# Pacing the indirect row gathers on the GpSimd queue in the edge loop of a GNN layer

A Trainium2 kernel in raw Bass, reviewed for correctness before it was run.

## The reference

~~~python
import numpy as np
import jax
import jax.numpy as jnp
def _softmax(x, axis=-1):
    return jax.nn.softmax(x, axis=axis)
def _gelu(x):
    return jax.nn.gelu(x, approximate=True)
def _silu(x):
    return jax.nn.silu(x)
def _sigmoid(x):
    return jax.nn.sigmoid(x)
def _layernorm(x, axis=-1, eps=1e-05):
    m = jnp.mean(x, axis=axis, keepdims=True)
    v = jnp.var(x, axis=axis, keepdims=True)
    return (x - m) / jnp.sqrt(v + eps)
def _scatter_add(tgt, idx, src, axis=0):
    return tgt.at[idx].add(src)
def _segment_sum(src, seg, n):
    return jax.ops.segment_sum(src, seg, n)
kernel_name = 'mk_gnn_preln_d1_gnn_r8_89997f'
def setup_inputs(seed: int=0):
    np.random.seed(seed)
    _w = jnp.asarray
    def _rec_inputs():
        import jax
        import jax.numpy as jnp
        _gk = jax.random.key(seed)
        x = -0.0009044 + 1 * jax.random.normal(jax.random.fold_in(_gk, 1), (12500, 32), jnp.float32)
        _s = jax.random.randint(jax.random.fold_in(_gk, 2), (200000,), 0, 12500, jnp.int32)
        _d = jax.random.randint(jax.random.fold_in(_gk, 3), (200000,), 0, 12500, jnp.int32)
        _loop = jnp.arange(12500, dtype=jnp.int32)
        src = jnp.concatenate([_s, _d, _loop])
        dst = jnp.concatenate([_d, _s, _loop])
        _o = jnp.argsort(dst, stable=True)
        src = src[_o]
        dst = dst[_o]
        edge_attr_32 = 0.000196303 + 1.00016 * jax.random.normal(jax.random.fold_in(_gk, 11), (412500, 32), jnp.float32)
        return (x, src, dst, edge_attr_32)
    x, src, dst, edge_attr_32 = _rec_inputs()
    def _L0_gnn_setup():
        import jax, jax.numpy as jnp
        import numpy as np
        N_NODES = 6250
        N_EDGES = 100000
        X_DIM = 32
        E_DIM = 32
        HID = 64
        OUT = 32
        key = jax.random.key(seed)
        ks = jax.random.split(key, 6)
        x = jax.random.normal(ks[0], (N_NODES, X_DIM), dtype=jnp.float32)
        edge_index = jax.random.randint(ks[1], (2, N_EDGES), 0, N_NODES, dtype=jnp.int64)
        edge_attr = jax.random.normal(ks[2], (N_EDGES, E_DIM), dtype=jnp.float32)
        in_dim = 2 * X_DIM + E_DIM
        W1 = jax.random.normal(ks[3], (in_dim, HID), dtype=jnp.float32) * (1.0 / np.sqrt(in_dim))
        b1 = jnp.zeros((HID,), dtype=jnp.float32)
        W2 = jax.random.normal(ks[4], (HID, OUT), dtype=jnp.float32) * (1.0 / np.sqrt(HID))
        b2 = jnp.zeros((OUT,), dtype=jnp.float32)
        return {'x': x, 'edge_index': edge_index, 'edge_attr': edge_attr, 'W1': W1, 'b1': b1, 'W2': W2, 'b2': b2}
    _L0_gnn_all = _L0_gnn_setup()
    _L0_gnn_in = {k: v for k, v in _L0_gnn_all.items() if k in ('W1', 'b1', 'W2', 'b2')}
    del _L0_gnn_all
    return {'x': x, 'src': src, 'dst': dst, 'edge_attr_32': edge_attr_32, 'L0_gnn_W1': _L0_gnn_in['W1'], 'L0_gnn_b1': _L0_gnn_in['b1'], 'L0_gnn_W2': _L0_gnn_in['W2'], 'L0_gnn_b2': _L0_gnn_in['b2']}
def reference(x, src, dst, edge_attr_32, L0_gnn_W1, L0_gnn_b1, L0_gnn_W2, L0_gnn_b2):
    import jax
    import jax.numpy as jnp
    def _L0_gnn_ref(x, edge_index, edge_attr, W1, b1, W2, b2):
        import jax, jax.numpy as jnp
        import numpy as np
        N_NODES = 6250
        N_EDGES = 100000
        X_DIM = 32
        E_DIM = 32
        HID = 64
        OUT = 32
        num_nodes = x.shape[0]
        rol, col = (edge_index[0], edge_index[1])
        e_feat = jnp.concatenate([x[rol], x[col], edge_attr], axis=-1)
        h = jax.nn.relu(e_feat @ W1 + b1)
        v = h @ W2 + b2
        x_cand = jax.ops.segment_max(v, col, num_segments=num_nodes)
        return jnp.maximum(x_cand, x[:, -v.shape[-1]:])
    edge_index = jnp.stack([src, dst])
    h = jnp.maximum(_layernorm(x, axis=-1), 0.0)
    x = x + _L0_gnn_ref(h, edge_index, edge_attr_32, L0_gnn_W1, L0_gnn_b1, L0_gnn_W2, L0_gnn_b2)
    return x
_drawn_inputs = setup_inputs
def setup_inputs(seed=0):
    import zlib
    import numpy as np
    out = dict(_drawn_inputs(seed))
    spreads = {'L0_gnn_b1': (0.0, 0.1), 'L0_gnn_b2': (0.0, 0.1)}
    factors = {}
    for name, (base, spread) in spreads.items():
        noise = np.random.default_rng([zlib.crc32(name.encode()), seed]).standard_normal(out[name].shape)
        drawn = base * np.exp(spread * noise) if base else spread * noise
        out[name] = jnp.asarray(drawn.astype(out[name].dtype))
    for name, factor in factors.items():
        out[name] = (out[name] * factor).astype(out[name].dtype)
    return out
~~~

## The kernel before

This version passed the check below.

Parts that the change does not touch are left out, as marked.

~~~python
from contextlib import ExitStack
import concourse.bass as bass
from concourse import mybir
F32 = mybir.dt.float32
F32R = mybir.dt.float32r
BF16 = mybir.dt.bfloat16
I32 = mybir.dt.int32
U32 = mybir.dt.uint32
ALU = mybir.AluOpType
ACT = mybir.ActivationFunctionType
AX = mybir.AxisListType
P = 128
Q = 4
COLS = 8
CE = P * COLS
RING = 8
FOUR = RING // 2
UNROLL = 2 * RING
TWO = 2
UP = UNROLL // TWO
IDX = 4 * RING
PRE = 5
GK = COLS - 1
SA = 14
SG = 7
ROUND = 1.5 * 2 ** 23
WIN = 64
ANY = P * Q
OUT_PART = 28
EPS = 1e-5
def gnn_layer(nc, x, src, dst, edge_attr, W1, b1, W2, b2, src_cols, dst_first, attr_rows, sel_rows, sel_cols, out):
    N, D = x.shape
    E = src.shape[0]
    HID = W1.shape[1]
    C = -(-E // CE)
    LAST = E - CE
    T = -(-N // P)
    TAIL = N - (T - 1) * P
    TG = -(-T // Q)
    NB = -(-C // P)
    NP_ROWS = T * P + WIN
    assert D == 32 and HID == 64 and W2.shape[1] == D and C % TWO == 1
    FULLP = N // T
    REST = N - FULLP * T
    assert FULLP < P and T == SA * SG
    CPAD = sel_rows.shape[0]
    SN = SA * D
    h_dram = nc.dram_tensor("h_rows", (N, D), F32, kind="Internal").ap()
    term_dram = nc.dram_tensor("term_rows", (NP_ROWS + 1, 2 * HID), F32, kind="Internal").ap()
    term_blocks = bass.AP(term_dram.tensor, 0, [[HID, 2], [2 * HID, NP_ROWS], [1, 2 * HID]])
    loc_dram = nc.dram_tensor("loc_rows", (2, C, ANY), BF16, kind="Internal").ap()
    keep_dram = nc.dram_tensor("keep_rows", (Q, C, 2 * P), BF16, kind="Internal").ap()
    key_dram = nc.dram_tensor("key_rows", (CPAD, P), F32, kind="Internal").ap()
# ... lines 54 to 56 left out
    with ctx:
        def sb(name, shape, dt=F32):
            return ctx.enter_context(nc.sbuf_tensor(name, shape, dt))
        def pb(name, shape=(P, 4 * P)):
            return ctx.enter_context(nc.psum_tensor(name, list(shape), F32))
        def sem(name):
            return ctx.enter_context(nc.semaphore(name))
        best = sb("best", [P, NP_ROWS])
        h_win = sb("h_win", [P, Q * TG, D])
        x_even = sb("x_even", [P, T, D])
        dst_rows = sb("dst_rows", [P, NB, CE], I32)
        firsts = sb("firsts", [1, C], I32)
        feat = sb("feat", [P, UNROLL, COLS, D])
        idx = sb("idx", [P, IDX, COLS], I32)
        end_all = sb("end_all", [P, C, COLS], BF16)
        ident_half = sb("ident_half", [P, P], BF16)
        term_ring = sb("term_ring", [P, RING, P])
        table = [sb(f"table{n}", [P, SG, SN], F32R) for n in range(2)]
        key_hot = sb("key_hot", [P, 2, SG, TWO * P], F32R)
        key_stage = sb("key_stage", [P, NB, P])
        key_src = sb("key_src", [P, NB, P], I32)
        off_src = sb("off_src", [P, CPAD], I32)
        off_key = sb("off_key", [P, CPAD])
        offset = sb("offset", [P, CPAD])
        sel_tmp = sb("sel_tmp", [P, SN])
        key_i = sb("key_i", [P, SG], I32)
        off_i = sb("off_i", [P, SA], I32)
        off_place = sb("off_place", [P, SA])
        edge_hot = sb("edge_hot", [P, 2, 4 * P])
        end_hot = sb("end_hot", [P, 2, COLS, WIN], F32R)
        feat_t = sb("feat_t", [P, RING, 4 * P])
        hidden = sb("hidden", [P, 2, 2, 2 * P])
        running = sb("running", [P, 2, 2, P])
        ends = [sb(f"ends{n}", [P, 2, 2, P], F32R) for n in range(2)]
        zeros = sb("zeros", [WIN + 1, 2 * HID])
        ident = sb("ident", [P, P])
        iota_i = sb("iota_i", [P, WIN], I32)
        place_i = sb("place_i", [P, 1], I32)
        place = sb("place", [P, 1])
        w1_blk = sb("w1_blk", [P, P])
        w1_dst = sb("w1_dst", [P, Q, HID])
        w2_blk = sb("w2_blk", [P, 2 * D])
        b1_col = sb("b1_col", [P, 1])
        b2_col = sb("b2_col", [P, 1])
        wrong = sb("wrong", [P, NB + 2])
        places = sb("places", [P, 2, NB])
        worst = sb("worst", [P, 1])
        flag_f = sb("flag_f", [1, 1])
        flag = sb("flag", [1, 1], I32)
        any_dst_h = sb("any_dst_h", [P, P])
        any_idx = sb("any_idx", [P, 2, Q], I32)
        mean = sb("mean", [P, T])
        var = sb("var", [P, T])
        rstd = sb("rstd", [P, T])
        base = sb("base", [P, 3, NB])
        root_first = sb("root_first", [P, 1])
        cent = best[:, 0:T * D].rearrange("p (t d) -> p t d", d=D)
        sq = best[:, T * D:2 * T * D].rearrange("p (t d) -> p t d", d=D)
        h_even = sq
        term_rows = best[:, 0:2 * T * HID].rearrange("p (t k) -> p t k", k=2 * HID)
        term_stage = term_rows[:, :, HID:2 * HID]
        turned_h = [running[:, par, :, :] for par in range(2)]
        falls = edge_hot[:].rearrange("p c e -> p (c e)")
        staged = [feat_t[:, 2 * n:2 * n + 2, :].rearrange("p a c -> p (a c)") for n in range(4)]
        loc_stage = staged[1].bitcast(BF16).rearrange("p (m e) -> p m e", m=2)
        keep_stage = staged[2].bitcast(BF16).rearrange("p (m q n) -> p m q n", m=2, q=Q)
        end_stage = staged[3].bitcast(BF16).rearrange("p (m e) -> p m e", m=2)
        any_feat = feat[:, 0, :, :].rearrange("p (r z a) d -> p r z a d", r=2, z=2)
        is_end = [staged[0], hidden[:].rearrange("p c r n -> p (c r n)")]
        result = feat[:].rearrange("p r c k -> p (r c k)")[:, 0:Q * TG * D].rearrange("p (t d) -> p t d", d=D)
        shared = dst_rows[:].rearrange("p b e -> p (b e)")
        LOCS, KEEPS = RING * ANY // 2, RING * P
        loc_ring = shared[:, 0:LOCS].bitcast(BF16).rearrange("p (r e) -> p r e", e=ANY)
        keep_ring = shared[:, LOCS:LOCS + KEEPS].bitcast(BF16).rearrange("p (r n) -> p r n", n=2 * P)
        key_ring = shared[:, LOCS + KEEPS:LOCS + 2 * KEEPS].bitcast(F32).rearrange("p (r e) -> p r e", e=P)
        any_dst = loc_ring[0:1, 0:2, :].rearrange("p r e -> p (r e)").bitcast(I32)
        ps_feat = pb("ps_feat")
        ps_hid = pb("ps_hid", (P, 2, 4 * P))
        ps_val = pb("ps_val")
        ps_turned = pb("ps_turned")
        ps_picked = pb("ps_picked")
        ps_iota = pb("ps_iota")
        ps_spare = pb("ps_spare")
        ps_flag = ps_turned[:, 2 * P:3 * P]
        ps_sel = ps_spare[:, 0:SN]
        ps_made = [ps_val, ps_spare]
        end_bank = [ps_feat[:], ps_hid[:, 0, :], ps_turned[:], ps_picked[:]]
        ps_place = ps_iota[:, 0:WIN]
        iota_view = ps_place.unsqueeze(1).broadcast_to([P, TWO * COLS, WIN])
        key_place = ps_iota[:, WIN:WIN + SG]
        fin_bank = [ps_feat[:], ps_hid[:, 0, :], ps_val[:], ps_spare[:]]
        PIECES = [(0, FULLP // 16 * 16), (FULLP // 16 * 16, FULLP)]
        s_names = """const_ready root_ready blocks_ready w_in row_pad pads dst_in firsts_in x_win_in
            cent_done sq_done var_ready std_ready norm_step h_even_done h_stored
            base_step fall_done keep_staged end_staged half_ready end_turned end_kept loc_staged stage_pad zeros_ready term_stored
            chunk_begun feat_turned feat_t_ready edge_hot_ready hid_sum hid_ready val_sum val_ready
            best_half run_ready ends_turned ends_ready ends_split pick_ready best_done best_zero
            check_step worst_ready flag_turned flag_ready
            fin_turned fin_max fin_step out_ready out_done
            key_pad key_in key_step key_made key_out off_step table_ready hots_made sel_sum sel_step sel_ready
            any_in any_gather_begun any_turned any_t_ready any_hid_sum any_hid_ready
            any_val_sum any_val_ready any_begun any_zero any_done any_all_done"""
        S = {n: sem(n) for n in s_names.split()}
        s_gather = [sem(f"gathered{r}") for r in range(UNROLL)]
        s_idx = [sem(f"idx_in{n}") for n in range(IDX // RING)]
        s_keep = [sem(f"keep_in{n}") for n in range(2)]
        s_key = [sem(f"key_in{n}") for n in range(2)]
        s_aux = [sem(f"aux_in{n}") for n in range(2)]
        s_x = [sem(f"x_in{n}") for n in range(2)]
        s_hwin = [sem(f"h_win_in{n}") for n in range(4)]
        s_any_gather = [sem(f"any_gathered{q}") for q in range(Q)]
        s_staged_out = [sem(f"stage_out{n}") for n in range(2)]
        s_ht_turned, s_ht_out, s_term_made, s_term_out = (
            [sem(f"{n}{par}") for par in range(2)]
            for n in ("ht_turned", "ht_out", "term_made", "term_out"))
        SPLIT = NP_ROWS - 3 * T * D // 2
        halves = [(0, T // 2), (T // 2, T)]
        NPART = FULLP + 1
        part = Q * -(-TG // 4)
        h_parts = [(a, min(a + part, T)) for a in range(0, T, part)]
        out_parts = [(a, min(a + OUT_PART, T)) for a in range(0, T, OUT_PART)]
        PER_HALF = [16 * (sum(z > a for a, z in PIECES) + (REST > t0)) for t0, _ in halves]
        EVEN = sum(PER_HALF)
        attr = edge_attr.rearrange("e f -> (e f)")
        AW = 4 * P
        NBD = 4 + 2 + 2 + 2 * Q
        AUX = 16 * (2 + FOUR)
        NP, NG = -(-C // TWO), -(-C // FOUR)
        LOOPS = (NP - PRE) // UP
        TURN = 16 * GK
        def known(s):
            return isinstance(s, int)
        def later(i, n):
            return not known(i) or n > 0
        def steps(eng, step, after={}):
            for v in range(PRE):
                step(0, v)
                if v in after:
                    after[v]()
            with eng.Fori(0, LOOPS) as i:
                for u in range(UP):
                    step(i, PRE + u)
            for v in range(PRE + UP * LOOPS, NP):
                step(0, v)
        def wide(i, v):
            return min(TWO, C - TWO * v) if known(i) else TWO
        def is_chunk(i, c):
            return not known(i) or c < C
        def load_rows(eng, s, half, count):
            lo = FOUR * half
            hi = lo + count
            eng.dma_start(loc_ring[:, lo:hi, :].rearrange("p c e -> p (c e)"),
                          loc_dram[:, bass.ds(s, count), :].rearrange("r c e -> r (c e)").unsqueeze(1)
                          .broadcast_to([2, WIN, count * ANY])).then_inc(s_aux[half], 16)
            eng.dma_start(feat_t[2 * D:P, lo:hi, :].rearrange("p c e -> p (c e)"),
                          attr_rows[:, s * AW:(s + count) * AW] if known(s)
                          else attr_rows[:, bass.ds(s * AW, count * AW)]).then_inc(s_aux[half], 16)
        def any_steps(eng, any_step):
            with eng.Fori(0, E // ANY) as c:
                any_step(c, c * ANY)
            any_step(E // ANY, E - ANY)
        def even_dmas(dma, dram, tile, to_dram, t0, t1, done):
            for a, z in PIECES:
                if z > a:
                    d = dram[a * T:z * T, :].rearrange("(p t) d -> p t d", t=T)[:, t0:t1, :]
                    s_ = tile[a:z, t0:t1, :]
                    (dma(d, s_) if to_dram else dma(s_, d)).then_inc(done, 16)
            t1 = min(t1, REST)
            if t1 > t0:
                d = dram[FULLP * T + t0:FULLP * T + t1, :].rearrange("(p t) d -> p t d", p=1)
                s_ = tile[FULLP:FULLP + 1, t0:t1, :]
                (dma(d, s_) if to_dram else dma(s_, d)).then_inc(done, 16)
        def win_dmas(dma, dram, tile, to_dram, t0, t1, done):
            full = min(t1, T - 1)
            d = dram[t0 * P:full * P, :].rearrange("(t p) d -> p t d", p=P)
            s_ = tile[:, t0:full, :]
            (dma(d, s_) if to_dram else dma(s_, d)).then_inc(done, 16)
            if t1 == T:
                d = dram[(T - 1) * P:N, :]
                s_ = tile[0:TAIL, T - 1, :]
                (dma(d, s_) if to_dram else dma(s_, d)).then_inc(done, 16)
        def node_terms(eng, copy, par):
            groups = list(range(par, TG, 2))
            def take_turned(n):
                eng.wait_ge(s_ht_turned[par], n + 1)
                if n >= 2:
                    eng.wait_ge(s_term_made[par], n - 1)
                copy(turned_h[par][:, n % 2, :], ps_made[par][:, 0:P]).then_inc(s_ht_out[par], 1)
            take_turned(0)
            for n, g in enumerate(groups):
                if n + 1 < len(groups):
# ... lines 248 to 255 left out
        def _(sp):
# ... lines 257 to 260 left out
            def load_terms(s, half, count):
                for slot in range(FOUR):
                    first = sp.value_load(firsts[0:1, bass.ds(s + min(slot, count - 1), 1)], min_val=0, max_val=N - 1)
                    sp.dma_start(term_ring[:, FOUR * half + slot, :], term_blocks[:, bass.ds(first, WIN), :]
                                 ).then_inc(s_aux[half], 16)
            def load_keep(s, half, count):
# ... lines 267 to 314 left out
                sp.wait_ge(S["loc_staged"], b + 1)
                for a in range(2):
                    sp.dma_start(loc_dram[1 - a, b * P:b * P + r, :], loc_stage[0:r, b % 2, ANY * a:ANY * a + ANY]
                                 ).then_inc(s_staged_out[b % 2], 16)
            sp.wait_ge(S["zeros_ready"], 1)
            sp.dma_start(term_dram[T * P:NP_ROWS + 1, :], zeros[:]).then_inc(S["term_stored"], 16)
            sp.wait_ge(S["zeros_ready"], 2)
            for a, z in h_parts:
                groups = -(-z // Q)
                sp.wait_ge(s_term_out[0], (groups + 1) // 2)
                sp.wait_ge(s_term_out[1], groups // 2)
                sp.dma_start(term_dram[a * P:z * P, :].rearrange("(t p) k -> p t k", p=P),
                             term_rows[:, a:z, :]).then_inc(S["term_stored"], 16)
            sp.wait_ge(S["h_stored"], EVEN)
            win_dmas(sp.dma_start, x, x_even, False, 0, T, S["x_win_in"])
            sp.wait_ge(S["firsts_in"], 16)
            for n in range(2):
                sp.wait_ge(s_staged_out[n], 48 * ((NB + 1 - n) // 2))
            sp.wait_ge(S["term_stored"], 16 * (1 + len(h_parts)))
            sp.wait_ge(S["check_step"], 2)
            sp.wait_ge(S["end_turned"], NB)
            sp.wait_ge(S["key_out"], 16 * -(-CPAD // P))
            for n in range(2):
                load_key(FOUR * n, n)
            for n in range(2):
                load_rows(sp, FOUR * n, n, FOUR)
                load_terms(FOUR * n, n, FOUR)
                load_keep(FOUR * n, n, FOUR)
            sp.wait_ge(S["hots_made"], 2)
            load_key(2 * FOUR, 0)
            def group(i, g):
                if is_chunk(i, FOUR * g + 3 * FOUR):
                    sp.wait_ge(S["hots_made"], i * UNROLL + 2 * g + 4)
                    load_key(i * (UNROLL * 2) + FOUR * g + 3 * FOUR, (g + 1) % 2)
                sp.wait_ge(S["hid_sum"], i * UNROLL + 2 * g + 2)
                if g % 2 == 0 and is_chunk(i, FOUR * g + 3 * RING):
                    load_idx(i * (UNROLL * 2 * COLS) + (FOUR * g + 3 * RING) * COLS, (g // 2 + 3) % 4)
                count = min(FOUR, C - FOUR * (g + 2)) if known(i) else FOUR
                load_terms(i * (UNROLL * 2) + FOUR * g + 2 * FOUR, g % 2, count)
                sp.wait_ge(S["run_ready"], i * UNROLL + 2 * g + 2)
                load_keep(i * (UNROLL * 2) + FOUR * g + 2 * FOUR, g % 2, count)
            with sp.Fori(0, (NG - 2) // 8) as i:
                for g in range(8):
                    group(i, g)
            for g in range((NG - 2) // 8 * 8, NG - 2):
                group(0, g)
            sp.wait_ge(S["best_done"], 1)
            sp.wait_ge(S["flag_ready"], 1)
            with sp.If(sp.value_load(flag[0:1, 0:1], min_val=0, max_val=1)):
                def any_step(c, at):
                    sp.wait_ge(S["any_done"], c + 1)
                    for r in range(2):
                        sp.dma_start(any_feat[:, r, 1, :, :],
                                     attr[bass.ds(at * D, ANY * D)].rearrange("(p r a k) -> p r a k", p=P, r=2, a=2)
                                     [:, r, :, :]).then_inc(S["any_in"], 16)
                    for n, vec in enumerate((src, dst)):
                        sp.dma_start(any_idx[:, n, :], vec[bass.ds(at, ANY)].rearrange("(p q) -> p q", q=Q)
                                     ).then_inc(S["any_in"], 16)
                    sp.dma_start(any_dst, dst[bass.ds(at, ANY)].rearrange("(a e) -> a e", a=1)
                                 ).then_inc(S["any_in"], 16)
                any_steps(sp, any_step)
            for n, (a, z) in enumerate(out_parts):
                sp.wait_ge(S["out_ready"], n + 1)
                win_dmas(sp.dma_start, out, result, True, a, z, S["out_done"])
            sp.wait_ge(S["out_done"], 16 * len(out_parts) + 16)
        @block.gpsimd
        def _(pool):
            nc.gpsimd.memset(ident[:], 0.0).then_inc(S["const_ready"], 1)
            pool.wait_ge(S["const_ready"], 1)
            nc.gpsimd.affine_select(out=ident[:], in_=ident[:], compare_op=ALU.not_equal, fill=1.0, base=0,
                                    pattern=[[-1, P]], channel_multiplier=1).then_inc(S["const_ready"], 1)
            nc.gpsimd.iota(iota_i[:], pattern=[[1, WIN]], base=1, channel_multiplier=0).then_inc(S["const_ready"], 1)
            nc.gpsimd.iota(place_i[:], pattern=[[0, 1]], base=0, channel_multiplier=1).then_inc(S["const_ready"], 1)
            nc.gpsimd.iota(key_i[:], pattern=[[1, SG]], base=0, channel_multiplier=SG).then_inc(S["const_ready"], 1)
            nc.gpsimd.iota(off_i[:], pattern=[[1, SA]], base=0, channel_multiplier=0).then_inc(S["const_ready"], 1)
            pool.wait_ge(S["blocks_ready"], 2)
            for a in range(2):
                for z, row in enumerate((0, 2 * D)):
                    k = 2 * D * z + D * a
                    pool.dma_start(w1_blk[k:k + D, HID * a:HID * a + HID], W1[row:row + D, :]).then_inc(S["w_in"], 16)
                pool.dma_start(w2_blk[HID * a:HID * a + HID, D * a:D * a + D], W2).then_inc(S["w_in"], 16)
                pool.dma_start(b1_col[HID * a:HID * a + HID, :], b1.rearrange("(p a) -> p a", a=1)).then_inc(S["w_in"], 16)
            pool.wait_ge(S["pads"], 1)
            for t in range(Q):
                pool.dma_start(w1_dst[D * t:D * t + D, t, :], W1[D:2 * D, :]).then_inc(S["w_in"], 16)
                pool.dma_start(b2_col[D * t:D * t + D, :], b2.rearrange("(p a) -> p a", a=1)).then_inc(S["w_in"], 16)
            pool.wait_ge(S["h_stored"], EVEN)
            def step(i, c):
                slot = c % UNROLL
                if c % RING == 0:
                    pool.wait_ge(s_idx[c // RING % 4], i * 16 + (c // IDX * 16 + 16))
                if c % TWO == 0 and (not known(i) or c >= UNROLL):
                    pool.wait_ge(S["feat_turned"], i * UNROLL + ((c - UNROLL) // TWO + 1))
                pool.sem_inc(S["chunk_begun"], 1)
                for k in range(GK):
                    nc.gpsimd.indirect_dma_start(
                        feat[:, slot, k, :], None, h_dram,
                        bass.IndirectOffsetOnAxis(ap=idx[:, c % IDX, k:k + 1].bitcast(U32), axis=0),
                    ).then_inc(s_gather[slot], 16)
            begin = UNROLL + (C - UNROLL) % IDX
            for c in range(begin):
                step(0, c)
            with pool.Fori(0, (C - begin) // IDX) as i:
                for u in range(IDX):
                    step(i, begin + u)
            pool.wait_ge(S["flag_ready"], 1)
            with pool.If(pool.value_load(flag[0:1, 0:1], min_val=0, max_val=1)):
                def any_step(c, at):
                    pool.wait_ge(S["any_in"], c * 80 + 80)
                    pool.sem_inc(S["any_gather_begun"], 1)
                    for q in range(Q):
                        for n, to in enumerate((any_feat[:, q // 2, 0, q % 2, :], any_dst_h[:, D * q:D * q + D])):
                            nc.gpsimd.indirect_dma_start(
                                to, None, h_dram,
                                bass.IndirectOffsetOnAxis(ap=any_idx[:, n, q:q + 1].bitcast(U32), axis=0),
                            ).then_inc(s_any_gather[q], 16)
                any_steps(pool, any_step)
            pool.wait_ge(S["x_win_in"], 32)
            for i, (a, z) in enumerate(out_parts):
                pool.wait_ge(S["fin_step"], i + 1)
                if z == T:
                    nc.gpsimd.tensor_add(result[0:TAIL, T - 1, :], result[0:TAIL, T - 1, :], x_even[0:TAIL, T - 1, :])
                    z = T - 1
                nc.gpsimd.tensor_add(result[:, a:z, :], result[:, a:z, :], x_even[:, a:z, :]
                                     ).then_inc(S["out_ready"], 1)
        @block.tensor
        def _(pe):
            pe.wait_ge(S["const_ready"], 2)
            pe.wait_ge(S["w_in"], 16 * NBD)
            def turn_h(g):
                for n, (a, z) in enumerate(h_parts):
                    if a == Q * g:
                        pe.wait_ge(s_hwin[n], 32 if z == T else 16)
                if g >= 2:
                    pe.wait_ge(s_ht_out[g % 2], g // 2)
                pe.transpose(ps_made[g % 2][:, 0:P], h_win[:, Q * g:Q * g + Q, :].rearrange("p t d -> p (t d)"),
                             ident[:]).then_inc(s_ht_turned[g % 2], 1)
            def turn_features(i, v):
                n = wide(i, v)
                pe.wait_ge(S["sel_ready"], i * UNROLL + TWO * v + n)
                for c in range(TWO * v, TWO * v + n):
                    slot = c % UNROLL
                    pe.wait_ge(s_gather[slot], i * TURN + (c // UNROLL * TURN + TURN))
                    for b in range(2):
                        to = 2 * P * (c % TWO) + P * b
                        mm = pe.transpose(ps_feat[:, to:to + P],
                                          feat[:, slot, Q * b:Q * b + Q, :].rearrange("p q d -> p (q d)"), ident[:])
                mm.then_inc(S["feat_turned"], 1)
            for g in range(2):
                turn_h(g)
            pe.wait_ge(S["half_ready"], 1)
            for b in range(NB):
                r = rows_of(b)
                pe.wait_ge(S["end_staged"], b + 1)
                if b >= 2:
                    pe.wait_ge(S["end_kept"], 2 * b - 2)
                for k in range(COLS):
                    mm = pe.matmul(end_bank[b % 2 * 2 + k // Q][:, P * (k % Q):P * (k % Q) + r],
                                   end_stage[0:r, b % 2, :].rearrange("r (p k) -> r k p", k=COLS)[:, k, :],
                                   ident_half[0:r, 0:r], start=True, stop=True)
                mm.then_inc(S["end_turned"], 1)
            for g in range(TG):
                pe.wait_ge(s_ht_out[g % 2], g // 2 + 1)
                if g >= 2:
                    pe.wait_ge(s_term_out[g % 2], g // 2)
                pe.matmul(ps_made[g % 2][:, 2 * P:4 * P], turned_h[g % 2][:, g // 2 % 2, :],
                          w1_dst[:].rearrange("p t k -> p (t k)"), start=True, stop=True
                          ).then_inc(s_term_made[g % 2], 1)
                if g + 2 < TG:
                    turn_h(g + 2)
            def select(i, c):
                pe.wait_ge(S["hots_made"], i * UP + c // TWO + 1)
                if not known(i) or c > 0:
                    pe.wait_ge(S["sel_step"], i * UNROLL + c)
                for g in range(SG):
                    for half in range(2):
                        mm = pe.matmul(ps_sel, key_hot[:, c // TWO % 2, g, P * (c % TWO):P * (c % TWO) + P],
                                       table[half][:, g, :], start=(g == 0 and half == 0),
                                       stop=(g == SG - 1 and half == 1))
                mm.then_inc(S["sel_sum"], 1)
            def first_layer(i, v):
                pe.wait_ge(S["edge_hot_ready"], i * UP + v + 1)
                pe.wait_ge(S["feat_t_ready"], i * UP + v + 1)
                for c in range(wide(i, v)):
                    slot = (TWO * v + c) % RING
                    pe.matmul(ps_hid[:, c, :], w1_blk[:], feat_t[:, slot, :], start=True, stop=False,
                              skip_group_check=True)
                    mm = pe.matmul(ps_hid[:, c, :], term_ring[:, slot, :], edge_hot[:, c, :],
                                   start=False, stop=True, skip_group_check=True)
                mm.then_inc(S["hid_sum"], 1)
            def second_layer(i, v):
                n = wide(i, v)
                pe.wait_ge(S["hid_ready"], i * UP + v + 1)
                for r in range(2):
                    mm = pe.matmul(ps_val[HID * r:HID * r + HID, 0:n * 2 * P], w2_blk[:], hidden[:, 0:n, r, :],
                                   start=True, stop=True, skip_group_check=True)
                mm.then_inc(S["val_sum"], 1)
            def turn_ends(i, v):
                if not later(i, v):
# ... lines 514 to 591 left out
        def _(act):
# ... lines 593 to 622 left out
            def rectify(i, v):
                n = wide(i, v)
                act.wait_ge(S["hid_sum"], i * UP + v + 1)
                nc.scalar.activation(hidden[:, 0:n, :, :].rearrange("p c r n -> p c (r n)"), ps_hid[:, 0:n, :], ACT.Relu,
                                     bias=b1_col[:, 0:1]).then_inc(S["hid_ready"], 1)
                if v % 2:
                    s = FOUR * (v // 2 + 2)
                    if not known(i):
                        load_rows(act, i * UNROLL + s, v // 2 % 2, FOUR)
                    elif s < C:
                        load_rows(act, s, v // 2 % 2, min(FOUR, C - s))
# ... lines 634 to 638 left out
            def take_features(i, v):
                n, slot = wide(i, v), TWO * v % RING
                act.wait_ge(S["feat_turned"], i * UP + v + 1)
                for r in range(2):
                    mm = nc.scalar.copy(feat_t[0:2 * D, slot:slot + n, 2 * P * r:2 * P * r + 2 * P],
                                        ps_feat[2 * D * r:2 * D * r + 2 * D, 0:2 * P * n]
                                        .rearrange("p (c e) -> p c e", c=n))
                mm.then_inc(S["feat_t_ready"], 1)
            def add_bias(i, v):
                n = wide(i, v)
                act.wait_ge(S["val_sum"], i * UP + v + 1)
                nc.scalar.activation(ps_val[:, 0:2 * P * n], ps_val[:, 0:2 * P * n], ACT.Identity, bias=b2_col[:, 0:1]
                                     ).then_inc(S["val_ready"], 1)
            def step(i, v):
                if later(i, v):
# ... lines 654 to 682 left out
        def _(dve):
# ... lines 684 to 810 left out
            def scan(i, v):
                n, slot = wide(i, v), TWO * v % RING
                if v % 2 == 0:
                    dve.wait_ge(s_keep[v // 2 % 2], i * 32 + (v // 4 * 16 + 16))
                dve.wait_ge(S["val_ready"], i * UP + v + 1)
                nc.vector.tensor_tensor_scan(running[:, 0:n, :, :].rearrange("p c b n -> p (c b n)"),
                                             keep_ring[:, slot:slot + n, :].rearrange("p c n -> p (c n)"),
                                             ps_val[:, 0:2 * P * n], 0.0, ALU.mult, ALU.max).then_inc(S["run_ready"], 1)
            def place_edges(i, v):
                n, slot = wide(i, v), TWO * v % RING
                if v % 2 == 0:
                    dve.wait_ge(s_aux[v // 2 % 2], i * (2 * AUX) + (v // 4 * AUX + AUX))
                if later(i, v):
                    dve.wait_ge(S["hid_sum"], i * UP + v)
                nc.vector.tensor_scalar(edge_hot[:, 0:n, :], loc_ring[:, slot:slot + n, :], place[:, 0:1], None,
                                        ALU.is_equal).then_inc(S["edge_hot_ready"], 1)
            def place_keys(i, v):
                slot = TWO * v % RING
                if v % 2 == 0:
                    dve.wait_ge(s_key[v // 2 % 2], i * 32 + (v // 4 * 16 + 16))
                nc.vector.tensor_tensor(
                    key_hot[:, v % 2, :, :],
                    key_ring[:, slot:slot + TWO, :].rearrange("p c e -> p (c e)").unsqueeze(1)
                    .broadcast_to([P, SG, TWO * P]),
                    key_place.unsqueeze(2).broadcast_to([P, SG, TWO * P]),
                    ALU.is_equal).then_inc(S["hots_made"], 1)
            def take_selected(i, c):
                if known(i) and c % TWO:
                    dve.wait_ge(S["sel_ready"], c)
                dve.wait_ge(S["sel_sum"], i * UNROLL + c + 1)
                nc.vector.scalar_tensor_tensor(
                    out=sel_tmp[:].rearrange("p (f a) -> p f a", a=SA),
                    in0=off_place[:].unsqueeze(1).broadcast_to([P, D, SA]),
                    scalar=offset[:, bass.ds(i * UNROLL + c, 1)],
                    in1=ps_sel.rearrange("p (f a) -> p f a", a=SA),
                    op0=ALU.is_equal, op1=ALU.mult).then_inc(S["sel_step"], 1)
                dve.wait_ge(S["sel_step"], i * UNROLL + c + 1)
                nc.vector.tensor_reduce(feat[:, c % UNROLL, GK, :], sel_tmp[:].rearrange("p (f a) -> p f a", a=SA),
                                        AX.X, ALU.add).then_inc(S["sel_ready"], 1)
            def place_ends(i, v):
                n, c = wide(i, v), TWO * v
                nc.vector.tensor_tensor(
                    end_hot[:, 0:n, :, :].rearrange("p c k n -> p (c k) n"), iota_view[:, 0:n * COLS, :],
                    (end_all[:, c:c + n, :] if known(i) else end_all[:, bass.ds(i * UNROLL + c, n), :])
                    .rearrange("p c k -> p (c k)").unsqueeze(2).broadcast_to([P, n * COLS, WIN]), ALU.is_equal)
            def split_ends(i, v):
# ... lines 857 to 861 left out
            def keep_best(i, v):
# ... lines 863 to 866 left out
                for c in range(n):
                    at = dve.value_load(firsts[0:1, bass.ds(i * UNROLL + TWO * v + c, 1)], min_val=0, max_val=N - 1)
                    if c > 0:
                        dve.wait_ge(S["best_half"], i * UP + v + 1)
# ... lines 871 to 919 left out
            with dve.If(dve.value_load(flag[0:1, 0:1], min_val=0, max_val=1)):
                nc.vector.memset(best[:], 0.0).then_inc(S["any_zero"], 1)
                dve.wait_ge(S["any_zero"], 1)
                dve.sem_inc(S["any_done"], 1)
                def any_step(c, at_):
                    dve.wait_ge(S["any_in"], c * 80 + 80)
                    dve.wait_ge(S["any_val_ready"], c + 1)
                    dve.sem_inc(S["any_begun"], 1)
                    with dve.Fori(0, P) as p:
                        for q in range(Q):
# ... lines 930 to 932 left out
                        dve.drain()
                    dve.sem_inc(S["any_done"], 1)
                any_steps(dve, any_step)
                dve.sem_inc(S["any_all_done"], 1)
            for i, (a, z) in enumerate(out_parts):
                for g in range(a // Q, -(-z // Q)):
# ... lines 939 to 947 left out
_OUT = "out_dram"
def kernel(x, src, dst, edge_attr_32, L0_gnn_W1, L0_gnn_b1, L0_gnn_W2, L0_gnn_b2):
# ... lines 950 to 967 left out
    for name, a in given.items():
        a = np.ascontiguousarray(a)
        arrays[name + "_in"] = a
        aps[name] = nc.dram_tensor(name + "_in", a.shape, mybir.dt.from_np(a.dtype), kind="ExternalInput").ap()
    aps["out"] = nc.dram_tensor(_OUT, arrays["x_in"].shape, F32, kind="ExternalOutput").ap()
# ... lines 973 to 976 left out
~~~

## The change

The GpSimd engine issues seven indirect gathers of `h_dram` rows per 1024-edge chunk, and until now it could queue many chunks of them at once. This version limits the number in flight to about two. Before each gather it waits until the gather two places earlier has completed, using the per-slot `s_gather` semaphores that already exist, and reaches back into the previous chunk's slot for the first two gathers. A new semaphore, `paced`, gives each of these waits an instruction of its own, as `chunk_begun` does at the start of a chunk.

~~~diff
--- before.py
+++ after.py
@@ -148,9 +148,9 @@
         PIECES = [(0, FULLP // 16 * 16), (FULLP // 16 * 16, FULLP)]
         s_names = """const_ready root_ready blocks_ready w_in row_pad pads dst_in firsts_in x_win_in
             cent_done sq_done var_ready std_ready norm_step h_even_done h_stored
             base_step fall_done keep_staged end_staged half_ready end_turned end_kept loc_staged stage_pad zeros_ready term_stored
-            chunk_begun feat_turned feat_t_ready edge_hot_ready hid_sum hid_ready val_sum val_ready
+            chunk_begun paced feat_turned feat_t_ready edge_hot_ready hid_sum hid_ready val_sum val_ready
             best_half run_ready ends_turned ends_ready ends_split pick_ready best_done best_zero
             check_step worst_ready flag_turned flag_ready
             fin_turned fin_max fin_step out_ready out_done
             key_pad key_in key_step key_made key_out off_step table_ready hots_made sel_sum sel_step sel_ready
@@ -406,8 +406,16 @@
                 if c % TWO == 0 and (not known(i) or c >= UNROLL):
                     pool.wait_ge(S["feat_turned"], i * UNROLL + ((c - UNROLL) // TWO + 1))
                 pool.sem_inc(S["chunk_begun"], 1)
                 for k in range(GK):
+                    if k >= 2:
+                        pool.wait_ge(s_gather[slot], i * TURN + (c // UNROLL * TURN + 16 * (k - 1)))
+                        pool.sem_inc(S["paced"], 1)
+                    elif c > 0:
+                        before = c - 1
+                        pool.wait_ge(s_gather[before % UNROLL],
+                                     i * TURN + (before // UNROLL * TURN + 16 * (GK - 1 + k)))
+                        pool.sem_inc(S["paced"], 1)
                     nc.gpsimd.indirect_dma_start(
                         feat[:, slot, k, :], None, h_dram,
                         bass.IndirectOffsetOnAxis(ap=idx[:, c % IDX, k:k + 1].bitcast(U32), axis=0),
                     ).then_inc(s_gather[slot], 16)
~~~

## The check

The check is the build for the chip, then a run in the instruction-level simulator with its race detector on. The run must end, and the outputs must be finite and agree with the reference within bounds. The ways it can end:

A. it passes
B. a data race: two accesses to the same memory (SBUF, PSUM or DRAM) that nothing orders, a PSUM bank conflict among them
C. a semaphore race: a wait that different increments can meet, or an increment or clear that is not ordered with a wait and can change what the wait sees
D. deadlock or hang: instructions wait on each other for ever, whether the build finds the cycle, the simulator stops, or the run times out
E. NaN or inf turns up in an output or on the way
F. wrong values: finite, but they differ from the reference by more than the check allows
G. a read of memory that was never written or still holds another tile's data, or an access out of bounds
H. the build refuses the kernel: no space, an operand or instruction that the hardware rules do not allow, or a check of the builder such as low-precision accumulation
I. the chip stops the program with an error

## The review, before the run

The change touches only the GpSimd `step`. It adds waits and one semaphore, and moves no data differently.

**Data hazards on `feat`.** A gather writes `feat[:, slot, k, :]`. The tensor engine reads that slot after `pe.wait_ge(s_gather[slot], i * TURN + (c // UNROLL * TURN + TURN))`. Reuse is held back by the wait on `feat_turned` at every even chunk. Both are unchanged. The PE waits for all 112 increments of a round, and no later round of that slot starts before the transpose, so its wait stays unambiguous.

**Deadlock.** E = 412500 and CE = 1024 give C = 403, so `begin` = 16 + 387 % 32 = 19, followed by 12 trips of 32 chunks.
- For `k >= 2` the wait needs `16 * (k - 1)` above the base, and k gathers of that chunk are already issued.
- For k = 0 and k = 1 the previous chunk needs 96 and 112, and all seven of its gathers are issued.
- Every wait is therefore reachable, and none depends on an engine that waits on this one.

**Loop scale.** The GpSimd loop advances 32 chunks per trip, which is two rounds of each slot, so the base should grow by `2 * TURN` = 224. The new waits use `i * TURN` = 112, which is the PE loop's scale, where a trip is 16 chunks.
- At i = 0 the values are right.
- At i = 1 the largest threshold for a slot is one full round above its scaled base, which the previous round has already reached. That round is ordered through `feat_turned`.
- From trip 1 onward the waits are stale and pace nothing. They cannot hang and cannot spoil data, because the pacing is not needed for correctness.

**What the new waits count.** Take chunk 0. Gathers k = 0 and k = 1 are issued back to back, and both do `.then_inc(s_gather[slot], 16)` on `s_gather[0]`. At k = 2 the engine waits for that semaphore to reach 16 with both still in flight.
- The 16 may be gather 0 alone, gather 1 alone, or a mixture of the two.
- The Trainium skill's DMA page says that a DMA's 16 increments come from engines that finish independently. It adds that a threshold can pass early when two DMAs in flight share a semaphore, and asks for one semaphore per in-flight slot. It also says that sharing a queue does not order completions.
- The same holds at k = 3 to 6, with thresholds 32 to 80 and two gathers outstanding. It holds at k = 0 of the next chunk, where 96 is awaited with gathers 5 and 6 outstanding. Only the k = 1 wait, at 112, is a full count.

The rest of the kernel appears to avoid this. `s_idx`, `s_keep`, `s_key`, `s_aux`, `s_hwin` and `s_any_gather` are split per buffer, and the visible DMA waits ask for everything outstanding on their semaphore. The new waits are the first visible ones that stop partway through in-flight DMAs.

No data depends on which gather met the threshold, so values stay right. A detector that examines semaphores would still object. The remaining doubt is whether it treats DMAs of one GpSimd queue as completing in order, in which case the kernel passes.

**Smaller items found safe.**
- `paced` is declared and is only ever incremented, like `chunk_begun`. It ends at 403 * 5 + 402 * 2 = 2819, below the 2912 that a `s_gather` slot already reaches.
- About 120 semaphores are used, against the 256 on the core, of which some are reserved.
- Register-based thresholds already occur in the PE loop. The extra expressions in the GpSimd body are a small build risk.
- Shapes, dtypes, PSUM use and numerics are untouched.

The place that deserves the least trust is `pool.wait_ge(s_gather[slot], ... 16 * (k - 1))`, from chunk 0 at k = 2.

Chances: A 25, B 2, C 66, D 2, E 0, F 1, G 1, H 3, I 0.

Forecast: C

## The result

The version failed with a semaphore race.

~~~text
SemaphoreRace: Pool (I-1335) waits for semaphore $176 gathered0 >= 16, which can be met by Pool (I-1330) (incremented it to 16) and also by Pool (I-1333) (incremented it to 32): on hardware the wait may pass after either.
~~~

## The repair

A later version passed the same check. Against the failing version:

~~~diff
--- before.py
+++ after.py
@@ -15,18 +15,20 @@
 CE = P * COLS
 RING = 8
 FOUR = RING // 2
 UNROLL = 2 * RING
 TWO = 2
 UP = UNROLL // TWO
 IDX = 4 * RING
 PRE = 5
 GK = COLS - 1
+LANES = 4
+NEAR = 2
 SA = 14
 SG = 7
 ROUND = 1.5 * 2 ** 23
 WIN = 64
 ANY = P * Q
 OUT_PART = 28
 EPS = 1e-5
 def gnn_layer(nc, x, src, dst, edge_attr, W1, b1, W2, b2, src_cols, dst_first, attr_rows, sel_rows, sel_cols, out):
     N, D = x.shape
@@ -151,19 +153,19 @@
             base_step fall_done keep_staged end_staged half_ready end_turned end_kept loc_staged stage_pad zeros_ready term_stored
             chunk_begun paced feat_turned feat_t_ready edge_hot_ready hid_sum hid_ready val_sum val_ready
             best_half run_ready ends_turned ends_ready ends_split pick_ready best_done best_zero
             check_step worst_ready flag_turned flag_ready
             fin_turned fin_max fin_step out_ready out_done
             key_pad key_in key_step key_made key_out off_step table_ready hots_made sel_sum sel_step sel_ready
             any_in any_gather_begun any_turned any_t_ready any_hid_sum any_hid_ready
             any_val_sum any_val_ready any_begun any_zero any_done any_all_done"""
         S = {n: sem(n) for n in s_names.split()}
-        s_gather = [sem(f"gathered{r}") for r in range(UNROLL)]
+        s_gather = [sem(f"gathered{r}") for r in range(LANES)]
         s_idx = [sem(f"idx_in{n}") for n in range(IDX // RING)]
         s_keep = [sem(f"keep_in{n}") for n in range(2)]
         s_key = [sem(f"key_in{n}") for n in range(2)]
         s_aux = [sem(f"aux_in{n}") for n in range(2)]
         s_x = [sem(f"x_in{n}") for n in range(2)]
         s_hwin = [sem(f"h_win_in{n}") for n in range(4)]
         s_any_gather = [sem(f"any_gathered{q}") for q in range(Q)]
         s_staged_out = [sem(f"stage_out{n}") for n in range(2)]
         s_ht_turned, s_ht_out, s_term_made, s_term_out = (
@@ -177,19 +179,19 @@
         out_parts = [(a, min(a + OUT_PART, T)) for a in range(0, T, OUT_PART)]
         PER_HALF = [16 * (sum(z > a for a, z in PIECES) + (REST > t0)) for t0, _ in halves]
         EVEN = sum(PER_HALF)
         attr = edge_attr.rearrange("e f -> (e f)")
         AW = 4 * P
         NBD = 4 + 2 + 2 + 2 * Q
         AUX = 16 * (2 + FOUR)
         NP, NG = -(-C // TWO), -(-C // FOUR)
         LOOPS = (NP - PRE) // UP
-        TURN = 16 * GK
+        TURN = 16 // LANES * GK
         def known(s):
             return isinstance(s, int)
         def later(i, n):
             return not known(i) or n > 0
         def steps(eng, step, after={}):
             for v in range(PRE):
                 step(0, v)
                 if v in after:
                     after[v]()
@@ -401,30 +403,27 @@
             pool.wait_ge(S["h_stored"], EVEN)
             def step(i, c):
                 slot = c % UNROLL
                 if c % RING == 0:
                     pool.wait_ge(s_idx[c // RING % 4], i * 16 + (c // IDX * 16 + 16))
                 if c % TWO == 0 and (not known(i) or c >= UNROLL):
                     pool.wait_ge(S["feat_turned"], i * UNROLL + ((c - UNROLL) // TWO + 1))
                 pool.sem_inc(S["chunk_begun"], 1)
                 for k in range(GK):
-                    if k >= 2:
-                        pool.wait_ge(s_gather[slot], i * TURN + (c // UNROLL * TURN + 16 * (k - 1)))
-                        pool.sem_inc(S["paced"], 1)
-                    elif c > 0:
-                        before = c - 1
-                        pool.wait_ge(s_gather[before % UNROLL],
-                                     i * TURN + (before // UNROLL * TURN + 16 * (GK - 1 + k)))
+                    at = GK * c + k
+                    if at >= NEAR:
+                        pool.wait_ge(s_gather[(at - NEAR) % LANES],
+                                     i * (IDX * TURN) + 16 * ((at - NEAR) // LANES + 1))
                         pool.sem_inc(S["paced"], 1)
                     nc.gpsimd.indirect_dma_start(
                         feat[:, slot, k, :], None, h_dram,
                         bass.IndirectOffsetOnAxis(ap=idx[:, c % IDX, k:k + 1].bitcast(U32), axis=0),
-                    ).then_inc(s_gather[slot], 16)
+                    ).then_inc(s_gather[at % LANES], 16)
             begin = UNROLL + (C - UNROLL) % IDX
             for c in range(begin):
                 step(0, c)
             with pool.Fori(0, (C - begin) // IDX) as i:
                 for u in range(IDX):
                     step(i, begin + u)
             pool.wait_ge(S["flag_ready"], 1)
             with pool.If(pool.value_load(flag[0:1, 0:1], min_val=0, max_val=1)):
                 def any_step(c, at):
@@ -456,19 +455,20 @@
                 if g >= 2:
                     pe.wait_ge(s_ht_out[g % 2], g // 2)
                 pe.transpose(ps_made[g % 2][:, 0:P], h_win[:, Q * g:Q * g + Q, :].rearrange("p t d -> p (t d)"),
                              ident[:]).then_inc(s_ht_turned[g % 2], 1)
             def turn_features(i, v):
                 n = wide(i, v)
                 pe.wait_ge(S["sel_ready"], i * UNROLL + TWO * v + n)
                 for c in range(TWO * v, TWO * v + n):
                     slot = c % UNROLL
-                    pe.wait_ge(s_gather[slot], i * TURN + (c // UNROLL * TURN + TURN))
+                    for at in range(GK * c + GK - LANES, GK * c + GK):
+                        pe.wait_ge(s_gather[at % LANES], i * (UNROLL * TURN) + 16 * (at // LANES + 1))
                     for b in range(2):
                         to = 2 * P * (c % TWO) + P * b
                         mm = pe.transpose(ps_feat[:, to:to + P],
                                           feat[:, slot, Q * b:Q * b + Q, :].rearrange("p q d -> p (q d)"), ident[:])
                 mm.then_inc(S["feat_turned"], 1)
             for g in range(2):
                 turn_h(g)
             pe.wait_ge(S["half_ready"], 1)
             for b in range(NB):
~~~

## Which parts matter

Each of these was run through the same check:

- only the part of the repair at lines 24 to 24 (from `SA = 14`) of the failing version: failed with a semaphore race, as before
- the repair without its part at lines 160 to 160 (from `s_gather = [sem(f"gathered{r}") for r in range(UNROLL)]`) of the failing version: passed the check
- the repair without its part at lines 186 to 186 (from `TURN = 16 * GK`) of the failing version: deadlocked ("DeadlockException: Deadlock detected! / simulate(): machine quiescent with 9 timeline(s) still parked — deadlock: /   core 0 I-2973: parked on SemWait { wait: SyncWait { sync_type: semaphore, id: 129, ant_name: Some("feat_turned"), wait_mode: sem_ge_reg, wait_value: None, wait_reg: Some("Pool_tmp_2970") }, receive_overhead_ns: 8 }")
- the repair without its part at lines 421 to 421 (from `).then_inc(s_gather[slot], 16)`) of the failing version: was refused by the build ("IndexError: list index out of range /   line 981, in kernel: gnn_layer(nc, **aps) /   line 382, in gnn_layer: @block.gpsimd")
- the repair without its part at lines 465 to 465 (from `pe.wait_ge(s_gather[slot], i * TURN + (c // UNROLL * TURN + TURN))`) of the failing version: was refused by the build ("IndexError: list index out of range /   line 559, in _: steps(pe, step, {1: turn_worst}) /   line 195, in steps: step(0, v)")

## Why

**The fault.** In `step`, every gather of a chunk signals the same semaphore with `.then_inc(s_gather[slot], 16)`. The new pacing waits stop partway through that count.

The tool's case is chunk 0. There `c > 0` is false, so gathers k = 0 and k = 1 are issued with no pacing wait between them. At k = 2 the code runs `pool.wait_ge(s_gather[slot], i * TURN + (c // UNROLL * TURN + 16 * (k - 1)))`, which is `gathered0 >= 16`. A threshold of 16 on slot 0 occurs only here, because from chunk 16 on the base is at least 112.

So I-1330 and I-1333 are the two gathers and I-1335 is the wait. Nothing orders one completion against the other. Either gather can be the one that satisfies the wait, and the checker reports that.

By the same arithmetic, k = 3 to 6 and the k = 0 wait at 96 also leave two gathers outstanding on one semaphore. The run stopped at the first, so those are not run.

The earlier version passed with one semaphore per slot. Its only printed wait on `s_gather`, in `turn_features`, asks for all seven gathers, a multiple of 112.

**The cure.** Gathers are numbered `at = GK * c + k`, and each signals `s_gather[at % LANES]`. The Pool waits for gather `at - NEAR` on its own lane. The two gathers that may be in flight, `at - 2` and `at - 1`, are on neighbouring lanes, so only `at - 2` can bring its lane to the threshold. The lane's next user is `at + 2`, which the Pool issues later. Increments on a lane are therefore ordered, and the ambiguity is removed rather than hidden.

The PE wait changes to match. It asks for the last four gathers of the chunk, one per lane, and the lane counts include the three earlier ones.

**Scales.** With `TURN` = 16 // 4 * 7 = 28, a Pool trip of 32 chunks adds 56 gathers per lane, or 896 = `IDX * TURN`. A PE trip of 16 chunks adds 448 = `UNROLL * TURN`. This also corrects the old `i * TURN` in the Pool loop, which was half of what 32 chunks add. That error is separate from the message, which arises at chunk 0.

**What the part runs decide.**
- The constants alone leave the race.
- Keeping 16 semaphores in the list still passes, so shortening it is not part of the cure.
- Keeping the old `TURN` deadlocks. In code order, the Pool waits for `feat_turned` before it issues a chunk's gathers, and the PE waits for gathers before the transposes that raise `feat_turned`. With `TURN` = 112, the PE's second loop trip asks for 1792 above its base where 448 are added. That is more than the Pool can issue while it may run only 16 chunks ahead. The printed line shows the Pool parked on `feat_turned`. That the PE is the other party is inferred, since the other eight parked lines are not printed. This part keeps the counts consistent; it does not itself remove the race.
- Leaving out the new `then_inc` or the new PE wait ends in an `IndexError`, because the old `slot` index runs past a list of four. Those two runs say nothing about the race.

The new Pool waits were not left out on their own. That lane signalling and lane waits remove the race together is read from the code and the passing version. Whether fewer lanes would suffice is not run.

## On a chip

On a chip the wait could pass early: the Trainium skill's DMA page says that two DMAs in flight on one semaphore can fill each other's count. By the code shown this would disturb only the pacing, since the data reader on the PE still waits for all 112 increments of the round. No run on a chip is shown.

## The review in hindsight

The forecast was right, and the review named the very wait in the message: "At k = 2 the engine waits for that semaphore to reach 16 with both still in flight." The deciding step was to set the threshold against the number of gathers already issued on that semaphore, and then to hold that the race counts even though "No data depends on which gather met the threshold".

The doubt it kept, whether gathers of one GpSimd queue count as completing in order, was settled by the run: the checker does not treat these two as ordered.

Its separate finding on the loop scale also stands by arithmetic. The repair replaces `i * TURN` with a base that grows by 896 per trip. No run isolates that error. No real flaw was found in the review.

## What to carry to other kernels

When a wait is added on a semaphore that several DMAs in flight increment, compare its threshold with everything that can be issued on that semaphore before the wait passes. Unless the uncounted ones are issued only after the wait, or after the counted ones have been waited for, anything short of the full outstanding count can be met by more than one of them, and issue from one queue does not order their completions, as the Trainium skill's DMA page states. To wait for a single DMA among several, give all that can be in flight together different semaphores. Then rescale every wait on those semaphores to the count that one trip of the waiting engine's own loop adds: the run that kept the old `TURN` deadlocked.
